# A change to a kernel

A Trainium2 kernel in raw Bass. Each change is traced through the code before it is run; then its result is given, and at the end why.

## The inputs

From the reference program:

~~~python
kernel_name = 'mk_seq_preln_d1_jaxref_r2_9c740d'
~~~

The reference program's inputs, by name, type and shape:

~~~text
L0_attn_x: float32 [8, 1024, 512]
L0_attn_W_DQ: float32 [512, 128]
L0_attn_W_UQ: float32 [128, 512]
L0_attn_W_QR: float32 [128, 256]
L0_attn_W_DKV: float32 [512, 128]
L0_attn_W_UK: float32 [128, 512]
L0_attn_W_UV: float32 [128, 512]
L0_attn_W_KR: float32 [512, 16]
L0_attn_W_O: float32 [512, 512]
L0_ffn_w_gate: float32 [1408, 512]
L0_ffn_w_up: float32 [1408, 512]
L0_ffn_w_down: float32 [512, 1408]
~~~

## The kernel

This version passes the check below. Parts that the changes do not touch are left out, as marked.

~~~python
from contextlib import ExitStack
import numpy as np
import concourse.bass as bass
from concourse import mybir
F32 = mybir.dt.float32
F32R = mybir.dt.float32r
I32 = mybir.dt.int32
ALU = mybir.AluOpType
ACT = mybir.ActivationFunctionType
AX_X = mybir.AxisListType.X
P = 128
BANK = 512
S = 1024
D = 512
HEADS, DH, DR = 16, 32, 16
LAT = 128
DC = D // P
NI = 4
GROUPS = HEADS // NI
F = 1408
FC = F // P
# ... lines 22 to 70 left out
class Front:
    def __init__(self, nc, ctx, t):
        def sb(name, shape, dt=F32):
            return ctx.enter_context(nc.sbuf_tensor("sb_" + name, shape, dt, side="right"))
        def sem(name):
            return ctx.enter_context(nc.semaphore(name))
        self.kq_raw = sb("kq_raw", [P, 2, S])
        self.qr = sb("qr0", [P, S], F32R)
        self.kr_hi, self.kr_lo = (sb(f"kr_{x}0", [P, S], F32R) for x in ("hi", "lo"))
# ... lines 80 to 120 left out
def projections(nc, t, B, front):
    with ExitStack() as ctx:
        def sb(name, shape, dt=F32):
            return ctx.enter_context(nc.sbuf_tensor("sb_" + name, shape, dt))
        def sem(name):
            return ctx.enter_context(nc.semaphore(name))
        O_LAT, O_KR, O_UQ, O_UK, O_UV, O_QR = 0, 1024, 1536, 2048, 2560, 3072
        NW = O_QR + 256
        ring = [ctx.enter_context(nc.psum_tensor(f"p1_ring{i}", [P, 2, BANK], F32)) for i in range(RING1)]
# ... lines 130 to 136 left out
        xin = sb("xin", [P, 2, 2, D])
        xhat = sb("xhat", [P, 2, 2, D])
# ... lines 139 to 212 left out
        def is_last(b):
            return isinstance(b, int) and b == B - 1
        block = ctx.enter_context(nc.Block())
        @block.sync
        def _(sp):
# ... lines 218 to 240 left out
            def load_first_group(b, half):
                if isinstance(b, int) and (b, half) == (B - 2, 0):
# ... lines 243 to 245 left out
                if isinstance(b, int) and (b, half) == (B - 2, 1):
                    front.load_queries(sp, 0, front.loaded[0], front.qr)
                    front.load_key(sp, 0, 0, front.loaded[0], front.kr_hi)
                if isinstance(b, int) and (b, half) == (B - 1, 0):
                    front.load_key(sp, 1, 0, front.loaded[0], front.kr_lo)
                    front.load_values(sp, 0, front.loaded[0], front.v)
            def body(n, b, half, last):
                def load_ahead(u):
                    if not (is_last(b) or half == 1 and isinstance(b, int) and b == B - 2):
# ... lines 255 to 281 left out
        def _(pool):
# ... lines 283 to 285 left out
            def inverse_deviation(m):
                pool.wait_ge(s_stat, m * 10 + 10)
                if not (isinstance(m, int) and m == 0):
# ... lines 289 to 299 left out
            def body(n, b, half, last):
                for k, name in enumerate(("KR", "R")):
                    if name == "KR":
                        a, b_ = turned_kr[:, 0, :], turned_kr[:, 1, :]
                        hi, lo = kr_out[0:DR, half, 0, :], kr_out[0:DR, half, 1, :]
                    else:
                        a, b_ = turned[:, 0], turned[:, 1]
                        hi, lo = r_out[:, half, 0], r_out[:, half, 1]
# ... lines 308 to 310 left out
                    pool.tensor_tensor(lo, a, hi, ALU.subtract).then_inc(rope_lo, 1)
# ... lines 312 to 315 left out
        def _(act):
# ... lines 317 to 327 left out
            def round_x(u, number, ring_slot):
                act.wait_ge(ps_ready, number + 1)
                src = ring[ring_slot][:].rearrange("p s (c q) -> p s c q", c=DC)
                dst = xt_hi[:, :, u * 256:(u + 1) * 256].rearrange("p c (s q) -> p s c q", s=2)
                for s in range(2):
                    i = act.copy(dst[:, s], src[:, s])
                i.then_inc(act_hi, 1)
            act.sem_inc(act_free, len(FREED_BY_ACT))
            for u in range(2):
                round_x(u, u, u)
# ... lines 338 to 341 left out
            def body(n, b, half, last):
                units = units_of(last)
                act.wait_ge(stored[half], b * STORES1 + STORES1)
                for name in units:
                    number = unit(n, units.index(name))
                    ps = ring[slot(units, name)]
                    if name[0] == "C":
                        act.wait_ge(ps_ready, number + 1)
                        act.copy(c_hi[:, int(name[1])], ps[:, 0]).then_inc(act_hi, 1)
                    elif name[0] == "X":
                        round_x(int(name[1]), number, slot(units, name))
                    elif name[0] in "KQ" and name != "KR":
                        k, m = "KQ".index(name[0]), int(name[1])
                        act.wait_ge(ps_ready, number + 1)
                        act.copy(kq_out[:, half, k, 2 * m:2 * m + 2, :], ps[:]).then_inc(act_free, 1)
                    elif name[0] == "V":
                        m = int(name[1])
                        act.wait_ge(ps_ready, number + 1)
# ... lines 360 to 372 left out
        def _(dve):
# ... lines 374 to 377 left out
            def row_stats(m):
# ... lines 379 to 387 left out
                if not (isinstance(m, int) and m == 0):
# ... lines 389 to 391 left out
            def rest_of_x(u, where, hi_count, free_count):
                dve.wait_ge(act_hi, hi_count)
                src = ring[where][:].rearrange("p s (c q) -> p s c q", c=DC)
                dst = xt_lo[:, :, u * 256:(u + 1) * 256].rearrange("p c (s q) -> p s c q", s=2)
                hi = xt_hi[:, :, u * 256:(u + 1) * 256].rearrange("p c (s q) -> p s c q", s=2)
                for s in range(2):
                    i = dve.tensor_tensor(dst[:, s], src[:, s], hi[:, s].bitcast(F32), ALU.subtract)
                i.then_inc(dve_free, 1)
                if u == 1:
                    own(dve, dve_free, free_count)
                    dve.sem_inc(xt_done, 1)
# ... lines 403 to 415 left out
            for u in range(2):
                rest_of_x(u, u, u + 1, len(FREED_BY_DVE))
# ... lines 418 to 438 left out
            def body(n, b, half, last):
                units = units_of(last)
                his = [u for u in HI1 if u in units]
                for name in units:
                    number = unit(n, units.index(name))
                    ps = ring[slot(units, name)]
# ... lines 445 to 451 left out
                    elif name == "KR":
                        pos = slice(half * BANK, (half + 1) * BANK)
                        dve.wait_ge(ps_ready, number + 1)
# ... lines 455 to 458 left out
                    elif name == "R":
                        pos = slice(half * BANK, (half + 1) * BANK)
                        dve.wait_ge(ps_ready, number + 1)
# ... lines 462 to 468 left out
                    elif name[0] == "X":
                        rest_of_x(int(name[1]), slot(units, name), hi_count,
# ... lines 471 to 480 left out
        def _(pe):
            pe.wait_ge(s_id, 16)
            def transposes(m, u, number, where):
                pe.wait_ge(xin_free, m * 2 + u + 1)
                for s in range(2):
                    for c in range(DC):
                        i = pe.transpose(ring[where][:, s, c * P:(c + 1) * P], xhat[:, u, s, c * P:(c + 1) * P], ident[:])
# ... lines 488 to 497 left out
            def body(n, b, half, last):
                units = units_of(last)
                for place, name in enumerate(units):
                    number = unit(n, place)
                    ps = ring[slot(units, name)]
# ... lines 503 to 507 left out
                    if name[0] == "X":
                        transposes(n + 1, int(name[1]), number, slot(units, name))
# ... lines 510 to 517 left out
                    elif name == "KR":
                        pe.wait_ge(s_wlo, 2)
                        i = three(ps[:, 0, :], [(w(O_KR + c * P), xt[c]) for c in range(DC)])
                    elif name[0] in "KQ":
                        if name in ("K0", "Q0") and not (last and name == "Q0"):
                            (freed_last if last else freed)(pe, n, "C0" if name == "K0" else "C1")
                        off, c = (O_UK, ckv) if name[0] == "K" else (O_UQ, cq)
                        for s in range(2):
                            i = three(ps[:, s, :], [(w(off + (2 * int(name[1]) + s) * P), c)])
                    elif name == "R":
                        if last:
                            freed_last(pe, n, "C1")
                        for k in range(2):
                            i = three(ps[:, k, :], [(w(O_QR + k * P), cq)])
                    else:
                        for s in range(2):
                            tok = slice((2 * int(name[1]) + s) * P, (2 * int(name[1]) + s + 1) * P)
                            i = three(ps[:, s, :], [((ckv[0][:, tok], ckv[1][:, tok]),
                                                     (w_hi[:, O_UV:O_QR], w_lo[:, O_UV:O_QR]))])
                    i.then_inc(ps_ready, 1)
            pe.wait_ge(s_wlo, 1)
            blocks(pe, body)
RING2 = 3
PROBS = 6
HALF = S // BANK
STEPS = [(half, j, max(0, P * (j - 4 * half))) for half in range(HALF) for j in range(4 * half + 4)]
NS = len(STEPS)
LOADS2 = 4 * 16
SUMS = [(4, 5), (6, 7)]
TOTAL_STEP = NS - 1
WARM_UP = 32
TOTAL = "total"
DENOMS = [0, 1, 2, 3, 8, 9, 10, 11, TOTAL]
DENOMS_AT = {3: [0], 4: [1], 5: [2], 6: [3], 9: [8], 11: [9]}
DENOMS_NEXT = [10, 11, TOTAL]
# ... lines 553 to 562 stand in the diff
class Ahead:
    def __init__(self, nc, ctx, t):
        def sb(name, shape, dt=F32):
            return ctx.enter_context(nc.sbuf_tensor("sb_" + name, shape, dt))
        def sem(name):
            return ctx.enter_context(nc.semaphore(name))
        self.ident = sb("ident3", [P, P])
        self.x1 = sb("x1", [P, 4, D])
        self.at_in = sb("at_in", [P, 2, GROUPS, P])
        self.x_in = sb("x_in", [P, 2, D])
        self.inv_in = sb("inv_in", [P, GROUPS, P])
        self.chunk = sb("chunk", [P, CHUNK])
        self.stage = sb("stage", [P, PREP_SLOTS, D])
        self.wo_hi, self.wo_lo = (sb(f"wo_{x}", [P, GROUPS, D], F32R) for x in ("hi", "lo"))
        self.at_hi, self.at_lo = (sb(f"at_{x}", [P, GROUPS, P], F32R) for x in ("hi", "lo"))
        self.in_loaded = [sem(f"in_loaded{i}") for i in range(2)]
        self.loads = [sem(f"prep_loaded{i}") for i in range(PREP_SLOTS + LATE_SLOTS)]
        self.pv_done = sem("pv_done")
        self.denoms_done = sem("denoms_done")
        self.ps_od = ctx.enter_context(nc.psum_tensor("ps_od", [P, 2, BANK], F32))
        self.s_id = sem("prep_ident")
        self.s_wo = sem("prep_wo")
        self.s_wo_hi = sem("prep_wo_hi")
        self.s_wo_lo = sem("prep_wo_lo")
        self.inv_loaded = sem("inv_loaded")
        self.at_divided = sem("at_divided")
        self.chunk_loaded = sem("chunk_loaded")
        self.chunk_inverted = sem("chunk_inverted")
        self.chunk_stored = sem("chunk_stored")
        self.at_rounded = sem("at_rounded")
        self.at_rest = sem("at_rest")
        self.at_v = t["at"].rearrange("(b g) p (j q) -> b j p g q", g=GROUPS, q=P)
        self.x_v = t["x"].rearrange("b (j p) d -> b j p d", p=P)
        self.dn, self.dinv = t["dn"], t["dinv"]
        self.inv_v = t["dinv"].rearrange("a p c -> (a p c)").rearrange("(b g i j q) -> b j i g q", g=GROUPS, i=NI, q=P,
# ... lines 598 to 604 stand in the diff
        b, j = (b + 1, j - TILES) if j >= TILES else (b, j)
        sp.dma_start(self.at_in[:, i], self.at_v[b, j]).then_inc(self.in_loaded[i], 16)
        sp.dma_start(self.x_in[:, i, :], self.x_v[b, j]).then_inc(self.in_loaded[i], 16)
    def load_inverse(self, sp, b, j):
        b, j = (b + 1, j - TILES) if j >= TILES else (b, j)
        for i in range(NI):
            sp.dma_start(self.inv_in[i * DH:(i + 1) * DH],
                         self.inv_v[b, j, i].unsqueeze(0).to_broadcast([DH, GROUPS, P])).then_inc(self.inv_loaded, 16)
    def divide_tile(self, pool, i, inverses, loads):
        pool.wait_ge(self.in_loaded[i], loads)
        pool.wait_ge(self.inv_loaded, inverses)
        at = self.at_in[:, i]
        pool.tensor_tensor(at, at, self.inv_in[:], ALU.mult).then_inc(self.at_divided, 1)
    def load_chunk(self, sp, a):
        sp.dma_start(self.chunk[:], self.dn[a]).then_inc(self.chunk_loaded, 16)
    def invert_chunk(self, dve):
        dve.reciprocal(self.chunk[:], self.chunk[:]).then_inc(self.chunk_inverted, 1)
    def store_chunk(self, sp, a):
        sp.dma_start(self.dinv[a], self.chunk[:]).then_inc(self.chunk_stored, 16)
    def load_job(self, sp, n, to):
        m, r, a, w = self.jobs[n]
        sp.dma_start(to[:, 0:w], self.mats[m][r * P:(r + 1) * P, a:a + w]).then_inc(self.loads[slot_of(n)], 16)
def attention(nc, t, B, front, ahead):
    with ExitStack() as ctx:
        def sb(name, shape, dt=F32):
            return ctx.enter_context(nc.sbuf_tensor("sb_" + name, shape, dt))
        def sem(name):
            return ctx.enter_context(nc.semaphore(name))
        scores = [ctx.enter_context(nc.psum_tensor(f"scores{i}", [P, 2, BANK], F32)) for i in range(RING2)]
        ps_o, ps_d = ahead.ps_od[:, 0, :], ahead.ps_od[:, 1, :]
# ... lines 635 to 704 left out
        def _(sp):
# ... lines 706 to 720 left out
            def store(it2, s, half):
                sp.wait_ge(o_free, half_no(it2, s, half) + 2)
                sp.dma_start(t["at"][it2 * 2 + s, :, half * BANK:(half + 1) * BANK],
# ... lines 724 to 735 left out
            def body(it2, s, first, last):
                if not first:
# ... lines 738 to 741 left out
                if s == 1 and not (isinstance(it2, int) and it2 == 0):
# ... lines 743 to 746 left out
                if not (isinstance(it2, int) and it2 == G2 - 1):
                    load_raw(it2 + 1, s)
                if last:
# ... lines 750 to 757 left out
                    for n in range(PREP_SLOTS):
# ... lines 759 to 762 left out
                if s == 1 and not (isinstance(it2, int) and it2 == 0):
                    sp.wait_ge(ahead.chunk_inverted, it2)
                    ahead.store_chunk(sp, it2 - 1)
                if s == 0:
                    if not (isinstance(it2, int) and it2 == G2 - 1):
# ... lines 768 to 781 left out
        def _(act):
# ... lines 783 to 793 left out
            def exponentials(it2, s, k, first, between=None):
                number = step_no(it2, s, k)
                off = STEPS[k][2]
                if first and PROBS - 2 <= k < PROBS:
                    act.wait_ge(front.stored[k - (PROBS - 2)], half_stored)
                act.wait_ge(pv_done, number + 1)
                if k >= PROBS and k - PROBS in DENOMS:
                    act.wait_ge(denoms_done, denom_no(it2, s, DENOMS.index(k - PROBS) + 1))
                if k < PROBS and k - PROBS + NS in DENOMS and not first:
                    act.wait_ge(denoms_done, denom_no(*preceding(it2, s), DENOMS.index(k - PROBS + NS) + 1))
                for n, x in enumerate(SUMS):
                    if k - PROBS in x:
                        act.wait_ge(summed, sums(it2, s, n + 1))
                    if k - PROBS + NS in x and not first:
                        act.wait_ge(summed, sums(*preceding(it2, s), n + 1))
                for pair in range(2):
                    act.wait_ge(sc_ready, number * 2 + (pair + 1))
# ... lines 811 to 826 left out
            def body(it2, s, first, last):
                for k in range(NS):
                    between = None
                    if k == 0 and not first:
# ... lines 831 to 833 left out
                    if k + 1 < NS:
                        exponentials(it2, s, k + 1, first, between)
                    elif not last:
                        exponentials(*following(it2, s), 0, False)
                    if k == 0 and not first:
# ... lines 839 to 855 left out
        def _(dve):
            dve.wait_ge(s_cst, 3)
            def clip(it2, s, k):
                number = step_no(it2, s, k)
                half, j, off = STEPS[k]
                dve.wait_ge(sc_free, number * 2 + (2 + RING2))
# ... lines 862 to 873 left out
            def add_up(it2, s, n, pair, first):
                a, b = SUMS[n]
                own(dve, clipped, step_no(it2, s, b) + 1)
                if not first:
# ... lines 878 to 897 left out
            def body(it2, s, first, last):
# ... lines 899 to 902 left out
                for k in range(NS):
                    if k + 1 < NS:
                        clip(it2, s, k + 1)
                    elif not last:
# ... lines 907 to 911 left out
                    elif k == 3 and s == 1:
# ... lines 913 to 917 left out
                    elif k == 1 and s == 0:
# ... lines 919 to 921 left out
                    elif k == 4 and s == 1:
# ... lines 923 to 927 left out
                    elif k == 2 and s == 0:
                        own(dve, w_scaled, scaled + 2)
                        dve.reciprocal(w_inv[:], w_scale[:]).then_inc(w_scaled, 1)
                    elif k == 10 and s == 1:
# ... lines 932 to 935 left out
                    elif k == 3:
# ... lines 937 to 940 left out
                    elif k == 4:
                        if not last:
                            rest_of_raw(*following(it2, s), 1)
                    elif k == 5:
                        add_up(it2, s, 0, 0, first)
                    elif k == 6:
                        add_up(it2, s, 0, 1, first)
                    elif k == 7:
                        add_up(it2, s, 1, 0, first)
                    elif k == 8:
                        add_up(it2, s, 1, 1, first)
                    elif k == 9:
                        add_sums(it2, s, 0)
                        if s == 1 and not (isinstance(it2, int) and it2 == 0):
                            dve.wait_ge(ahead.chunk_loaded, it2 * 16)
                            ahead.invert_chunk(dve)
                    elif k == 10:
                        add_sums(it2, s, 1)
                    elif k == 11 and s == 0:
                        own(dve, w_scaled, scaled + 4)
                        if first:
# ... lines 962 to 964 left out
                    elif k == 11:
# ... lines 966 to 971 left out
        def _(pe):
# ... lines 973 to 976 left out
            def score(it2, s, k):
                number = step_no(it2, s, k)
# ... lines 979 to 985 left out
                pe.wait_ge(sc_free, number * 2 + 2)
                for n, (key, query) in enumerate(rounds):
                    for i in range(NI):
                        rows = slice(DH * i, DH * i + DH)
                        mm = pe.matmul(scores[(2 * k + i // 2) % RING2][:, i % 2, off:BANK], key[s][rows, keys],
                                       query[s][rows, queries], start=(n == 0), stop=(n == len(rounds) - 1))
                        if n == len(rounds) - 1 and i % 2 == 1:
                            mm.then_inc(sc_ready, 1)
            def weigh(it2, s, k):
                number = step_no(it2, s, k)
                half, j, off = STEPS[k]
                pe.wait_ge(clipped, number + 1)
# ... lines 998 to 1000 left out
                for i in range(NI):
                    rows = slice(DH * i, DH * i + DH)
                    mm = pe.matmul(ps_o[rows, off:BANK], v_sb[s][:, j, rows], probs(k)[:, i, off:BANK],
# ... lines 1004 to 1022 left out
            def body(it2, s, first, last):
                for k in range(NS):
                    if k + 1 < NS:
                        score(it2, s, k + 1)
                    elif not last:
# ... lines 1028 to 1030 left out
                    elif not first:
# ... lines 1032 to 1040 left out
RING3 = 4
UNITS3 = ["WO", "HT0", "G0", "HT1", "G1", "G2", "XT", "DN"]
# ... lines 1043 to 1048 left out
PREP_SLOTS = 7
GATE_JOBS = 2 * FC
SLICES = [(0, 512), (512, 1024), (1024, F)]
HT_CHUNKS = [(0, 8), (8, FC)]
X_STEPS = 1 + SCALES_STEPS + 1 + ROUND_STEPS + 1
def feed_forward(nc, t, B, ahead):
    with ExitStack() as ctx:
        def sb(name, shape, dt=F32):
            return ctx.enter_context(nc.sbuf_tensor("sb_" + name, shape, dt))
        def sem(name):
            return ctx.enter_context(nc.semaphore(name))
        ring = [ctx.enter_context(nc.psum_tensor(f"p3_ring{i}", [P, 2, BANK], F32)) for i in range(RING3 - 1)]
        ring.append(ahead.ps_od)
# ... lines 1062 to 1064 left out
        wg_hi, wg_lo = (sb(f"wg_{x}", [P, 2, DC, F], F32R) for x in ("hi", "lo"))
        wd_hi, wd_lo = (sb(f"wd_{x}", [P, FC, D], F32R) for x in ("hi", "lo"))
        tiles = B * S // P
        bodies = tiles // UNROLL3
        xq = sb("xq", [P, D])
        x_big = sb("x_big", [P, D])
        tmp = sb("fp4_tmp", [P, D])
        xt_hi, xt_lo = (sb(f"xq_{x}", [P, DC, P], F32R) for x in ("hi", "lo"))
# ... lines 1073 to 1076 left out
        ht_hi, ht_lo = (sb(f"ht_{x}", [P, FC, P], F32R) for x in ("hi", "lo"))
# ... lines 1078 to 1082 left out
        x_amax, x_scale, x_inv = (sb(f"x_{n}", [P, D // QB]) for n in ("amax", "scale", "inv"))
# ... lines 1084 to 1090 left out
        ps_free = sem("p3_ps_free")
# ... lines 1092 to 1106 left out
        def flags(q, r):
            return (isinstance(q, int) and q * UNROLL3 + r == 0,
                    isinstance(q, int) and q * UNROLL3 + r == tiles - 1)
        def exists(q, r):
            return not isinstance(q, int) or 0 <= q * UNROLL3 + r < tiles
        def place(q, r, name):
            i = q * UNROLL3 + r if isinstance(q, int) else None
# ... lines 1114 to 1120 left out
        def number(q, r, name):
            return q * (len(UNITS3) * UNROLL3) + place(q, r, name)
        def where(q, r, name):
            return place(q, r, name) % RING3
        def count(q, r, each, plus=0):
            return q * (UNROLL3 * each) + (r * each + plus)
        def iterations(eng, body):
            def four(q):
                for r in range(UNROLL3):
                    body(q, r)
            four(0)
            if bodies > 2:
                with eng.Fori(1, bodies - 1, 1) as q:
                    four(q)
            four(bodies - 1)
        def h_slot(r, s):
            return (3 * r + s) % 2
        last_dn = t["dn"].rearrange("a p c -> (a p c)").rearrange("(g i q) -> g i q", i=NI, q=S)[B * GROUPS - 1, :, BANK:S]
        out_v = t["out"].rearrange("b (j p) d -> b j p d", p=P)
        jobs = ahead.jobs
        turned = sem("prep_turned")
        hi = sem("prep_hi")
        lo = sem("prep_lo")
        def split_at(n):
            m, r, a, w = jobs[n]
            if m < 2:
                return (wg_hi[:, m, :, r * P:(r + 1) * P], wg_lo[:, m, :, r * P:(r + 1) * P])
            c = slice(a // P, (a + w) // P)
            return (wd_hi[:, c, r * P:(r + 1) * P], wd_lo[:, c, r * P:(r + 1) * P])
        def slot(n):
            i = slot_of(n)
            if i < PREP_SLOTS:
                return stage[:, i]
# ... lines 1154 to 1160 stand in the diff
        @block.sync
        def _(sp):
            def store(b, j):
                q, r = b * HALF + j // UNROLL3, j % UNROLL3
                sp.wait_ge(ps_free, number(q, r + 1, "DN") + RING3 + 1)
                sp.sem_inc(result_seen, 1)
                b, j = (b - 1, j + TILES) if j < 0 else (b, j)
                sp.dma_start(out_v[b, j], x1[:, r % 4, :]).then_inc(stored[r % 4], 16)
            for n in range(PREP_SLOTS, len(jobs)):
                earlier = [m for m in range(n) if slot_of(m) == slot_of(n)]
# ... lines 1171 to 1177 stand in the diff
                    sp.dma_start(last_dn, last_d[0:P:DH, :]).then_inc(last_stored, 16)
            sp.wait_ge(ps_free, number(0, -1, "WO") + RING3 + 1)
            sp.wait_ge(last_stored, 32)
            ahead.load_chunk(sp, 2 * B - 1)
            ahead.load_tile(sp, 0, 2)
            sp.wait_ge(ahead.at_divided, 2)
            ahead.load_inverse(sp, 0, 2)
            def body(b, j):
                q, r = b * HALF + j // UNROLL3, j % UNROLL3
                if exists(q, r + 3):
                    sp.wait_ge(ps_free, number(q, r, "WO") + RING3 + 1)
                    ahead.load_tile(sp, b, j + 3)
                if exists(q, r - 1):
                    store(b, j - 1)
                if exists(q, r + 3):
                    sp.wait_ge(ahead.at_divided, count(q, r, 1, 3))
                    ahead.load_inverse(sp, b, j + 3)
                if isinstance(b, int) and (b, j) == (0, 1):
                    sp.wait_ge(ahead.chunk_inverted, 2 * B)
                    ahead.store_chunk(sp, 2 * B - 1)
                if isinstance(b, int) and (b, j) == (0, 2):
                    sp.wait_ge(ahead.chunk_stored, 16 * (2 * B + 2))
            for j in range(TILES):
                body(0, j)
            if B > 2:
                with sp.Fori(1, B - 1, 1) as b:
                    for j in range(TILES):
                        body(b, j)
            if B > 1:
# ... lines 1207 to 1209 left out
            for i in range(4):
                sp.wait_ge(stored[i], 16 * (bodies + 1))
        @block.gpsimd
        def _(pool):
            pool.memset(mhalf[:], -0.5).then_inc(s_rstd, 1)
            pool.wait_ge(s_rstd, 1)
            for i in range(4):
                pool.sem_inc(stored[i], 16)
            def divide(q, r):
                ahead.divide_tile(pool, r % 2, count(q, r, 16 * NI, 16 * NI), count(q, r // 2 * 2, 16, 32))
            def rest_of_attention(q, r):
                pool.wait_ge(at_rounded, count(q, r, 1, 1))
                pool.tensor_tensor(at_lo[:], at_in[:, r % 2], at_hi[:].bitcast(F32), ALU.subtract).then_inc(at_rest, 1)
            def inverse_deviation(q, r):
                pool.wait_ge(ln_steps, count(q, r, 3, 3))
                pool.tensor_tensor(rstd[:], vareps[:], mhalf[:], ALU.pow).then_inc(s_rstd, 1)
            def hidden_y(q, r, s):
                a, b = SLICES[s]
                x = blocks_of(h[:, a:b])
                pool.wait_ge(h_scaled, count(q, r, 3 * SCALES_STEPS, (s + 1) * SCALES_STEPS))
                pool.tensor_tensor(x, x, spread(h_inv[:, a // QB:b // QB], (b - a) // QB), ALU.mult).then_inc(h_y, 1)
            def hidden_q(q, r, s):
                a, b = SLICES[s]
                x = blocks_of(h[:, a:b])
                pool.wait_ge(h_round, count(q, r, 3 * ROUND_STEPS, (s + 1) * ROUND_STEPS))
                pool.tensor_tensor(x, x, spread(h_scale[:, a // QB:b // QB], (b - a) // QB), ALU.mult).then_inc(h_q, 1)
            divide(0, 1)
            inverse_deviation(0, 0)
            rest_of_attention(0, 1)
# ... lines 1239 to 1247 stand in the diff
                hidden_q(q, r, 0)
                hidden_y(q, r, 2)
                hidden_q(q, r, 1)
                hidden_q(q, r, 2)
            iterations(pool, body)
        @block.scalar
        def _(act):
            def round_attention(q, r):
                act.wait_ge(ahead.at_divided, count(q, r, 1, 1))
                if exists(q, r - 1):
                    act.wait_ge(ps_ready, number(q, r - 2, "WO") + 1)
                act.copy(at_hi[:], at_in[:, r % 2]).then_inc(at_rounded, 1)
            def magic_x(q, r):
                act.wait_ge(x_chain, count(q, r, X_STEPS, 1 + SCALES_STEPS + 1))
                act.mul(x_big[:], xq[:], MAGIC).then_inc(x_magic, 1)
            def magic_h(q, r, s):
                a, b = SLICES[s]
                act.wait_ge(h_y, count(q, r, 3, s + 1))
                if not (flags(q, r)[0] and s < 2):
                    act.wait_ge(h_round, count(q, r, 3 * ROUND_STEPS, (s - 1) * ROUND_STEPS))
                act.mul(h_big[:, h_slot(r, s), 0:b - a], h[:, a:b], MAGIC).then_inc(h_magic, 1)
            def silu_of(q, r, s):
                a, b = SLICES[s]
                act.wait_ge(ps_ready, number(q, r, f"G{s}") + 1)
                if not (flags(q, r)[0] and s < 2):
                    before = number(q, r, "G0") if s == 2 else number(q, r - 1, f"G{s + 1}")
                    act.wait_ge(ps_free, before + RING3 + 1)
                act.activation(silu[:, h_slot(r, s), 0:b - a], ring[where(q, r, f"G{s}")][:, 0, 0:b - a],
                               ACT.Silu).then_inc(silu_done, 1)
            def round_x(q, r, it):
                act.wait_ge(ps_ready, number(*it, "XT") + 1)
                act.copy(xt_hi[:], ring[where(*it, "XT")][:, 0, :].rearrange("p (c q) -> p c q", c=DC)).then_inc(x_hi, 1)
            def round_hidden(q, r, j):
                a, b = HT_CHUNKS[j]
                name = f"HT{j}"
                act.wait_ge(ps_ready, number(q, r, name) + 1)
                src = ring[where(q, r, name)][:].rearrange("p s (c q) -> p (s c) q", q=P)
                act.copy(ht_hi[:, a:b], src[:, 0:b - a]).then_inc(ht_rounded, 1)
            def round_job(n):
                act.wait_ge(turned, n + 1)
                act.copy(split_at(n)[0], job_out(n)).then_inc(hi, 1)
# ... lines 1289 to 1324 stand in the diff
                magic_h(q, r, 1)
                if exists(q, r + 1):
                    round_x(q, r + 1, (q, r))
                magic_h(q, r, 2)
            iterations(act, body)
            for j in range(2):
                round_hidden(bodies - 1, UNROLL3, j)
        @block.vector
        def _(dve):
            dve.sem_inc(ps_free, RING3)
            def read_out(q, r, name):
                dve.wait_ge(ps_ready, number(q, r, name) + 1)
                return ring[where(q, r, name)]
            def residual(q, r, it):
                ps = read_out(*it, "WO")
                dve.wait_ge(stored[r % 4], count(q, r // 4 * 4, 4, 16))
                dve.wait_ge(in_loaded[r % 2], count(q, r // 2 * 2, 16, 32))
                x = x1[:, r % 4, :]
                dve.tensor_tensor(x, ps[:, 0, :], x_in[:, r % 2, :], ALU.add).then_inc(ps_free, 1)
                own(dve, ps_free, number(*it, "WO") + RING3 + 1)
                dve.bn_stats(stats[:], x).then_inc(ln_steps, 1)
                own(dve, ln_steps, count(q, r, 3, 1))
                dve.sem_inc(stats_seen, 1)
                dve.bn_aggr(moments[:], stats[:]).then_inc(ln_steps, 1)
                own(dve, ln_steps, count(q, r, 3, 2))
                dve.tensor_scalar(vareps[:], moments[:, 1:2], LN_EPS, None, ALU.add).then_inc(ln_steps, 1)
            def x_to_y(q, r):
                n = count(q, r, X_STEPS)
                dve.wait_ge(s_rstd, count(q, r, 1, 2))
# ... lines 1354 to 1359 left out
                dve.tensor_tensor(x, x, spread(x_inv[:], D // QB), ALU.mult).then_inc(x_chain, 1)
            def x_to_q(q, r):
# ... lines 1362 to 1366 left out
                dve.tensor_tensor(x, x, spread(x_scale[:], D // QB), ALU.mult).then_inc(x_chain, 1)
            def rest_of_x(q, r, it):
                dve.wait_ge(x_hi, count(q, r, 1, 1))
                dve.tensor_tensor(xt_lo[:], ring[where(*it, "XT")][:, 0, :].rearrange("p (c q) -> p c q", c=DC),
                                  xt_hi[:].bitcast(F32), ALU.subtract).then_inc(ps_free, 1)
            def hidden(q, r, s):
                a, b = SLICES[s]
                ps = ring[where(q, r, f"G{s}")]
                dve.wait_ge(silu_done, count(q, r, 3, s + 1))
                dve.tensor_tensor(h[:, a:b], ps[:, 1, 0:b - a], silu[:, h_slot(r, s), 0:b - a],
                                  ALU.mult).then_inc(ps_free, 1)
                own(dve, ps_free, number(q, r, f"G{s}") + RING3 + 1)
                n = slice(a // QB, b // QB)
                fp4_scales(dve, h[:, a:b], h_amax[:, n], h_scale[:, n], h_inv[:, n], h_scaled,
                           count(q, r, 3 * SCALES_STEPS, s * SCALES_STEPS))
            def round_hidden(q, r, s):
                a, b = SLICES[s]
                dve.wait_ge(h_magic, count(q, r, 3, s + 1))
                fp4_round(dve, h[:, a:b], h_big[:, h_slot(r, s), 0:b - a], tmp[:, 0:b - a], h_round,
                          count(q, r, 3 * ROUND_STEPS, s * ROUND_STEPS))
            def rest_of_hidden(q, r, j):
                a, b = HT_CHUNKS[j]
                dve.wait_ge(ht_rounded, count(q, r - 1, 2, j + 1))
                src = ring[where(q, r, f"HT{j}")][:].rearrange("p s (c q) -> p (s c) q", q=P)
                dve.tensor_tensor(ht_lo[:, a:b], src[:, 0:b - a], ht_hi[:, a:b].bitcast(F32),
                                  ALU.subtract).then_inc(ps_free, 1)
            def result(q, r):
                ps = read_out(q, r + 1, "DN")
                x = x1[:, r % 4, :]
                dve.tensor_tensor(x, ps[:, 0, :], x, ALU.add).then_inc(ps_free, 1)
            def rest_of_job(n):
                d_hi, d_lo = split_at(n)
# ... lines 1399 to 1415 stand in the diff
                if following:
                    residual(q, r + 1, (q, r))
# ... lines 1418 to 1443 stand in the diff
                    rest_of_x(q, r + 1, (q, r))
                round_hidden(q, r, 2)
                if exists(q, r - 1):
                    result(q, r - 1)
                if first:
                    dve.wait_ge(ahead.chunk_loaded, 16 * 2 * B)
                    ahead.invert_chunk(dve)
            iterations(dve, body)
            for j in range(2):
                rest_of_hidden(bodies - 1, UNROLL3, j)
            result(bodies - 1, 3)
        @block.tensor
        def _(pe):
            def start(q, r, name):
                pe.wait_ge(ps_free, number(q, r, name) + 1)
                return ring[where(q, r, name)]
            PASSES = ((0, 0), (0, 1), (1, 0))
            def project(q, r, it):
                ps = start(*it, "WO")
                pe.wait_ge(at_rest, count(q, r, 1, 1))
                at, wo = (at_hi, at_lo), (wo_hi, wo_lo)
                for g in range(GROUPS):
                    for a, b in PASSES:
                        i = pe.matmul(ps[:, 0, :], at[a][:, g, :], wo[b][:, g, :], start=(g == 0 and a == b == 0),
                                      stop=(g == GROUPS - 1 and a == 1))
                i.then_inc(ps_ready, 1)
            def gate_up(q, r, s):
                a0, b0 = SLICES[s]
# ... lines 1472 to 1485 stand in the diff
                i.then_inc(ps_ready, 1)
            def turn_x(q, r, it):
                ps = start(*it, "XT")
                pe.wait_ge(x_chain, count(q, r, X_STEPS, X_STEPS))
                for c in range(DC):
                    i = pe.transpose(ps[:, 0, c * P:(c + 1) * P], xq[:, c * P:(c + 1) * P], ident[:])
                i.then_inc(ps_ready, 1)
            def turn_hidden(q, r, j):
                a, b = HT_CHUNKS[j]
                ps = start(q, r, f"HT{j}")
                pe.wait_ge(h_q, count(q, r - 1, 3, 2 + j))
                for c in range(a, b):
                    e = c - a
                    i = pe.transpose(ps[:, e // 4, (e % 4) * P:(e % 4 + 1) * P], h[:, c * P:(c + 1) * P], ident[:])
                i.then_inc(ps_ready, 1)
            def down(q, r):
                ps = start(q, r + 1, "DN")
                pe.wait_ge(ps_free, number(q, r + 1, "HT1") + RING3 + 1)
                ht, wd = (ht_hi, ht_lo), (wd_hi, wd_lo)
                for c in range(FC):
                    for a, b in PASSES:
                        i = pe.matmul(ps[:, 0, :], ht[a][:, c, :], wd[b][:, c, :], start=(c == 0 and a == b == 0),
                                      stop=(c == FC - 1 and a == 1))
                i.then_inc(ps_ready, 1)
# ... lines 1510 to 1517 stand in the diff
                    pe.wait_ge(d_copied, 1)
                for c in range(w // P):
                    i = pe.transpose(job_bank(n)[:, c * P:(c + 1) * P], slot(n)[:, c * P:(c + 1) * P], ident[:])
# ... lines 1521 to 1533 stand in the diff
                    project(q, r + 1, (q, r))
                for s in range(3):
                    if s < 2 and exists(q, r - 1):
                        turn_hidden(q, r, s)
                    gate_up(q, r, s)
                if following:
                    turn_x(q, r + 1, (q, r))
                if exists(q, r - 1):
                    down(q, r - 1)
            iterations(pe, body)
            for j in range(2):
                turn_hidden(bodies - 1, UNROLL3, j)
            down(bodies - 1, 3)
def latent_attention_block(nc, x, w_dq, w_uq, w_qr, w_dkv, w_uk, w_uv, w_kr, w_o, w_all, ident, rope, out):
    B = x.shape[0]
    def scratch(name, shape):
        return nc.dram_tensor(name, shape, F32, kind="Internal").ap()
    t = dict(x=x, W_DQ=w_dq, W_UQ=w_uq, W_QR=w_qr, W_DKV=w_dkv, W_UK=w_uk, W_UV=w_uv, W_KR=w_kr, W_O=w_o,
             w_all=w_all, ident=ident, rope=rope, out=out,
             kq=scratch("kq", (2, B * HEADS, DH, S)), rq=scratch("rq", (B * HEADS, 2, DR, S)),
             kr=scratch("kr", (2, 2 * B, DR, S)), v=scratch("v", (B * GROUPS, S, P)),
             at=scratch("at", (B * GROUPS, P, S)), dn=scratch("dn", (2 * B, P, CHUNK)),
             dinv=scratch("dinv", (2 * B, P, CHUNK)), wq_all=scratch("wq_all", w_all.shape))
    with ExitStack() as ctx:
        with ExitStack() as front_ctx:
            front = Front(nc, front_ctx, t)
            projections(nc, t, B, front)
            ahead = Ahead(nc, ctx, t)
            attention(nc, t, B, front, ahead)
# ... lines 1563 to 1584 left out
~~~

## The check

Each version is built for the chip and then run in the instruction-level simulator with its race detector on. The run must end, and the outputs must be finite and agree with the reference within bounds. A version can fail by a data race, a semaphore race, a deadlock, NaN or inf, wrong values, a read of memory that it has not written, or a refusal by the build. The simulator fills memory that was never written with NaN and refuses most reads of bytes that still belong to an earlier tile.

## Change 1, to the kernel above

~~~diff
--- before.py
+++ after.py
@@ -553,10 +553,12 @@
 DENOMS_HALF = 4
 DENOM_STEP = 6
 LATE_SLOTS = 4
-FIRST_LATE = 28
-LATE = {28: 7, 29: 8, 30: 9, 31: 10, 32: 2, 33: 1}
+FIRST_LATE = 16
+ALONE = 10
+AMONG = [(ALONE, 16), (16, 26), (26, 34)]
+NEEDED = [8, 16, 22]
 def slot_of(n):
-    return LATE[n] if n >= FIRST_LATE else n % PREP_SLOTS
+    return PREP_SLOTS + n % LATE_SLOTS if n >= FIRST_LATE else n % PREP_SLOTS
 def used_in(n):
     return sum(slot_of(m) == slot_of(n) for m in range(n))
 CHUNK = 2 * NI * S // P
@@ -598,7 +600,7 @@
                                                                       j=TILES)
         self.mats = [t["wq_all"].rearrange("a b c -> (a b c)")[m * F * D:(m + 1) * F * D]
                      .rearrange("(r c) -> r c", c=(D, D, F)[m]) for m in range(3)]
-        self.jobs = [(m, r, 0, D) for m in range(2) for r in range(FC)]
+        self.jobs = [(m, r, 0, D) for rows in (range(4), range(4, 8), range(8, FC)) for m in range(2) for r in rows]
         self.jobs += [(2, r, a, b - a) for r in range(DC) for a, b in SLICES]
     def load_tile(self, sp, b, j):
         i = j % 2
@@ -1154,7 +1156,7 @@
             late = (ht_hi, ht_lo)[(i - PREP_SLOTS) // 2].bitcast(F32)[:].rearrange("p c q -> p (c q)")
             return late[:, (i % 2) * D:(i % 2 + 1) * D]
         def job_bank(n):
-            return ring[n % RING3 if n < GATE_JOBS else 1 + n % 2][:, 1]
+            return ring[n % RING3 if n < ALONE else 1 + n % 2 if n < AMONG[2][0] else 2 + n % 2][:, 1]
         def job_out(n):
             return job_bank(n)[:, 0:jobs[n][3]].rearrange("p (c q) -> p c q", q=P)
         block = ctx.enter_context(nc.Block())
@@ -1171,7 +1173,7 @@
                 if earlier:
                     sp.wait_ge(turned, earlier[-1] + 1)
                 ahead.load_job(sp, n, slot(n))
-                if n == 11:
+                if n == 9:
                     sp.wait_ge(o_copied, 1)
                     sp.dma_start(t["at"][B * GROUPS - 1, :, BANK:S], last_o[:]).then_inc(last_stored, 16)
                     sp.wait_ge(d_copied, 1)
@@ -1239,9 +1241,12 @@
             def body(q, r):
                 if exists(q, r + 1):
                     inverse_deviation(q, r + 1)
+                if flags(q, r)[0]:
+                    hidden_y(q, r, 0)
                 if exists(q, r + 2):
                     divide(q, r + 2)
-                hidden_y(q, r, 0)
+                if not flags(q, r)[0]:
+                    hidden_y(q, r, 0)
                 if exists(q, r + 2):
                     rest_of_attention(q, r + 2)
                 hidden_y(q, r, 1)
@@ -1289,36 +1294,38 @@
             act.wait_ge(ahead.pv_done, all_weighed)
             act.wait_ge(ahead.denoms_done, all_denoms)
             act.copy(last_d[:], ring[3][:, 1]).then_inc(d_copied, 1)
-            for n in range(GATE_JOBS):
+            for n in range(ALONE):
                 round_job(n)
                 if n == 0:
                     act.copy(last_o[:], ring[3][:, 0]).then_inc(o_copied, 1)
                 if n == 5:
                     round_attention(0, 1)
-                if n == 8:
+                if n == 6:
                     magic_x(0, 0)
-                if n == 15:
-                    round_x(0, 0, (0, -1))
+            round_x(0, 0, (0, -1))
             def body(q, r):
                 first = flags(q, r)[0]
                 if exists(q, r - 1):
                     round_hidden(q, r, 0)
                 if first:
-                    for n in range(GATE_JOBS, 25):
+                    for n in range(ALONE, 14):
                         round_job(n)
                 if exists(q, r + 1):
                     magic_x(q, r + 1)
                 if first:
-                    for n in range(25, FIRST_LATE):
+                    for n in range(14, AMONG[1][0]):
                         round_job(n)
                 silu_of(q, r, 0)
                 if exists(q, r - 1):
                     round_hidden(q, r, 1)
                 if first:
-                    for n in range(FIRST_LATE, len(jobs)):
+                    for n in range(*AMONG[1]):
                         round_job(n)
                 silu_of(q, r, 1)
                 magic_h(q, r, 0)
+                if first:
+                    for n in range(*AMONG[2]):
+                        round_job(n)
                 if exists(q, r + 2):
                     round_attention(q, r + 2)
                 silu_of(q, r, 2)
@@ -1399,17 +1406,16 @@
                 dve.wait_ge(hi, n + 1)
                 dve.tensor_tensor(d_lo, job_out(n), d_hi.bitcast(F32), ALU.subtract).then_inc(lo, 1)
             dve.tensor_tensor(at_lo[:], at_in[:, 0], at_hi[:].bitcast(F32), ALU.subtract).then_inc(at_rest, 1)
-            for n in range(GATE_JOBS):
+            for n in range(ALONE):
                 rest_of_job(n)
                 if n == 3:
                     residual(0, 0, (0, -1))
                 if n == 5:
                     dve.wait_ge(last_stored, 32)
                     x_to_y(0, 0)
-                if n == 9:
+                if n == 7:
                     x_to_q(0, 0)
-                if n == 17:
-                    rest_of_x(0, 0, (0, -1))
+            rest_of_x(0, 0, (0, -1))
             def body(q, r):
                 following = exists(q, r + 1)
                 first = flags(q, r)[0]
@@ -1418,26 +1424,32 @@
                 if exists(q, r - 1):
                     rest_of_hidden(q, r, 0)
                 if first:
-                    for n in range(GATE_JOBS, 24):
+                    for n in range(ALONE, 13):
                         rest_of_job(n)
                 if following:
                     x_to_y(q, r + 1)
                 if first:
-                    for n in range(24, FIRST_LATE):
+                    for n in range(13, AMONG[1][0]):
                         rest_of_job(n)
                 hidden(q, r, 0)
                 if first:
-                    for n in range(FIRST_LATE, 30):
+                    for n in range(AMONG[1][0], 19):
                         rest_of_job(n)
                 if following:
                     x_to_q(q, r + 1)
                 if exists(q, r - 1):
                     rest_of_hidden(q, r, 1)
                 if first:
-                    for n in range(30, len(jobs)):
+                    for n in range(19, AMONG[2][0]):
                         rest_of_job(n)
                 hidden(q, r, 1)
+                if first:
+                    for n in range(AMONG[2][0], 28):
+                        rest_of_job(n)
                 round_hidden(q, r, 0)
+                if first:
+                    for n in range(28, len(jobs)):
+                        rest_of_job(n)
                 hidden(q, r, 2)
                 round_hidden(q, r, 1)
                 if following:
@@ -1472,14 +1484,18 @@
                 ps = start(q, r, f"G{s}")
                 if s == 0:
                     pe.wait_ge(ps_free, number(q, r - 1, "XT") + RING3 + 1)
-                if flags(q, r)[0] and s == 2:
+                if flags(q, r)[0]:
+                    pe.wait_ge(lo, AMONG[2][0] if s == 2 else NEEDED[s])
+                if isinstance(q, int) and (q, r, s) == (0, 1, 1):
                     pe.wait_ge(lo, len(jobs))
                 xt, wg = (xt_hi, xt_lo), (wg_hi, wg_lo)
                 for c in range(DC):
                     for a, b in PASSES:
                         at = 3 * c + PASSES.index((a, b))
-                        if flags(q, r)[0] and s < 2 and at % 2 == 0:
-                            turn_weights(GATE_JOBS + 6 * s + at // 2)
+                        if flags(q, r)[0] and s == 0 and at % 2 == 0:
+                            turn_weights(AMONG[0][0] + at // 2)
+                        if flags(q, r)[0] and s > 0 and at < AMONG[s][1] - AMONG[s][0]:
+                            turn_weights(AMONG[s][0] + at)
                         for m in range(2):
                             i = pe.matmul(ps[:, m, 0:b0 - a0], xt[a][:, c, :], wg[b][:, m, c, a0:b0],
                                           start=(c == 0 and a == b == 0), stop=(c == DC - 1 and a == 1))
@@ -1510,8 +1526,10 @@
             def turn_weights(n):
                 w = jobs[n][3]
                 pe.wait_ge(ahead.loads[slot_of(n)], 16 * (used_in(n) + 1))
-                if n >= GATE_JOBS:
-                    pe.wait_ge(lo, max(GATE_JOBS, n - 1))
+                if n == AMONG[2][0] + 1:
+                    pe.wait_ge(ps_free, number(0, 0, "G0") + RING3 + 1)
+                elif n >= ALONE:
+                    pe.wait_ge(lo, max(ALONE, n - 1) if n != AMONG[2][0] else n)
                 elif n >= RING3:
                     pe.wait_ge(lo, n - RING3 + 1)
                 elif n == RING3 - 1:
@@ -1521,13 +1539,11 @@
                 i.then_inc(turned, 1)
             pe.wait_ge(ahead.s_id, 16)
             pe.wait_ge(ahead.s_wo_lo, GROUPS)
-            for n in range(GATE_JOBS):
+            for n in range(ALONE):
                 turn_weights(n)
                 if n == 3:
                     project(0, 0, (0, -1))
-                if n == 13:
-                    turn_x(0, 0, (0, -1))
-            pe.wait_ge(lo, GATE_JOBS)
+            turn_x(0, 0, (0, -1))
             def body(q, r):
                 following = exists(q, r + 1)
                 if following:
~~~

### Trace

1. Hunks in order.
- Constants: `FIRST_LATE` 28→16, `ALONE`=10, `AMONG`, `NEEDED`; `slot_of` puts jobs from 16 on in slots 7..10.
- `self.jobs`: gate and up rows interleaved as 0-3, 4-7, 8-10.
- `job_bank`: rings n%4 below 10, 1+n%2 below 26, 2+n%2 after, always half 1.
- SP: the last `at`/denominator stores move from n==11 to n==9.
- Pool: the first `hidden_y(0,0,0)` goes ahead of `divide(0,2)`.
- Act, DVE: jobs redistributed over prologue and first body; `magic_x`, `x_to_q`, `round_x`, `rest_of_x` moved.
- PE: new `lo` waits in `gate_up`, new interleaving, new waits in `turn_weights`, `pe.wait_ge(lo, GATE_JOBS)` gone.

2. Job numbers. Rows 0-3 give n=0..7 (m=0 then m=1), rows 4-7 give 8..15, rows 8-10 give 16..21, and 4×3 down jobs give 22..33, so 34 in all. G0 reads columns 0..511, jobs 0..7: `NEEDED[0]`=8. G1 reads 512..1023, jobs 8..15: 16. G2 reads 1024..1407, jobs 16..21, and waits `lo` ≥ 26. DVE raises `lo` only after `hi`, so both halves are written. `wg_hi[:, m, :, r * P:(r + 1) * P]` keeps the later writes in other columns.

3. Does every job get turned once? Prologue 0..9. G0: at=0,2,..,10 gives 10..15. G1: at=0..9 gives 16..25. G2: at=0..7 gives 26..33. Act: 0..9, 10..13, 14..15, 16..25, 26..33. DVE: 0..9, 10..12, 13..15, 16..18, 19..25, 26..27, 28..33. All three match in order.

4. Slots. 16→7, 17→8, 18→9, 19→10, 20→7, up to 33→8. Slots 7 and 8 lie in `ht_hi` columns 512..1023 and 0..511; 9 and 10 in `ht_lo`. Each row of those tensors has 11×128=1408 words, so they fit. Job 20 is loaded after `turned` ≥ 17, job 33 after 30. PE waits `loads[slot] ≥ 16*(used_in+1)`, with one load of a slot in flight. `round_hidden` first writes `ht_hi` after Act passed job 33's `turned`, and `rest_of_hidden` first writes `ht_lo` after DVE passed job 33. Closed.

5. Do the late loads now start too soon? Job 16 follows job 15, which waits `turned` ≥ 9. Job 8 waits `lo` ≥ 5, so Act has passed `pv_done` and `denoms_done`. It does not imply `last_stored` 32, as DVE waits for that after job 5. The definitions of `last_o` and `last_d` are left out. The printed guard before `x_to_y(0, 0)` protects an x-side buffer; nothing printed places them in `ht_hi` or `ht_lo`.

6. Ring numbers. `place` is partly left out, but `ps_free` counts units in DVE order: WO0=0, XT0=1, WO1=2, G0=3, G1=4, G2=5, XT1=6, then WO=7, HT0=8, G0=9, HT1=10, G1=11, matching eight units per tile. With four rings, G0 of tile 0 is in ring 3, G1 in ring 0, G2 in ring 1, XT1 in ring 2.

7. PSUM against the units. G0 writes ring 3 both halves; jobs 3 and 7 used half 1, and `lo` ≥ 8 covers them. Half 0 held `last_o`: `lo` ≥ 8 passes DVE's `last_stored` wait, which follows `o_copied`. G1 in ring 0 follows job 8 (`lo` ≥ 16). G2 in ring 1 follows job 24 (`lo` ≥ 26). XT0 in ring 1 and WO1 in ring 2 use half 0, while jobs use half 1: separate 2 KiB banks, which the Trainium skill's PSUM page counts as separate for collisions and for the zero region.

8. Job against job. Job 10, ring 1, waits `lo` ≥ 10, past job 9 in ring 1. Job 11, ring 2, waits 10. Job 12 waits 11, past job 10. Job 26, ring 2, waits 26, past job 25 in ring 2. Job 27, ring 3, waits `ps_free` ≥ 3+4+1=8: four initial, then WO0, XT0, WO1, G0, so DVE has read G0's half 1. Job 28 waits 27, job 29 waits 28. Closed.

9. Second tile. WO2 (7) takes ring 3 half 0 after `ps_free` ≥ 8; jobs use half 1 there. HT0 takes ring 0, free of jobs. G0(0,1) takes ring 1, whose last job is 24. HT1 holds three chunks, ring 2 half 0 only. G1(0,1) takes ring 3 both halves, whose last job is 33; the wait at `(q, r, s) == (0, 1, 1)` demands `lo` ≥ 34. `down(0, 0)` follows, so wd is complete too.

10. Prologue cycle? PE turns 0..9 needing at most `lo` ≥ 6. SP at n==9 has waited only `turned` ≥ 3, then `o_copied` and `d_copied`, both met by Act around job 0. DVE after job 5 waits `last_stored`, then runs `x_to_y`. Act after job 6 waits for that in `magic_x`; DVE's job 6 has its `hi` already, DVE's job 7 needs Act past `magic_x`, whose source `x_to_y` lies earlier on DVE. `x_to_q` after job 7 has `x_magic`. `turn_x` then runs, and `round_x` and `rest_of_x` follow. Pool's `rest_of_attention(0, 1)` meets Act at n==5. No cycle.

11. First body, G0. DVE does `residual(0, 1)`, jobs 10..12, `x_to_y(0, 1)`; Act does 10..13 then `magic_x(0, 1)`. DVE's job 12 needs Act at 12 only, and `x_to_y` waits on Pool's `inverse_deviation(0, 1)`, fed by `residual`. Jobs 13..15 follow on DVE, 14..15 on Act. PE ends G0 after job 15, whose wait is `lo` ≥ 14. Act's silu 0 and DVE's `hidden(0)` follow.

12. Does SP hold up the pool into a cycle? SP finishes its loads only at `turned` ≥ 30, inside G2, and only then issues `load_tile(0, 2)`; `divide(0, 2)` waits for it. Turn 29 needs `lo` ≥ 28, so Act must pass `magic_h(0, 0, 0)`, needing `h_y` ≥ 1. With `divide` first on Pool that would close a circle; the moved `hidden_y(q, r, 0)` precedes it and needs only `hidden(0)` on DVE. `round_hidden(0)` before DVE's job 28 needs `h_magic` 1, already issued. Jobs 30..33 go on, SP loads the tile and the inverse, Pool divides, Act's `round_attention(0, 2)` and Pool's `rest_of_attention` proceed, then `hidden_y(1)` releases `magic_h(1)`. `hidden(2)` on DVE waits only on silu 2. Open to the end, no cycle.

13. DVE's last wait, `chunk_loaded` 32B, is met after SP's loop; SP's own waits there are `ps_free` ≥ 5 and `last_stored`, both earlier. `at_in[:, 0]` is overwritten after WO0 is freed, past its readers.

14. Weighing. The riskiest access is job 27's transpose into ring 3 half 1, closed by the `ps_free` ≥ 8 wait; the riskiest order is Pool's, closed by the moved `hidden_y`. The unseen home of `last_o` and `last_d` is the remaining doubt. The forecast is a pass.

Verdict before the run: it passes the check (chance of passing: 82 in 100).

### Result

The version passed the check. It also gave the right result on a Trainium2 chip.

## Why change 1 passed

A near version deadlocked:

~~~text
DeadlockException: Deadlock detected!
simulate(): machine quiescent with 38 timeline(s) still parked — deadlock:
  core 0 I-5820: parked on SemWait { wait: SyncWait { sync_type: semaphore, id: 204, ant_name: Some("prep_turned"), wait_mode: sem_ge_imm, wait_value: Some(29), wait_reg: None }, receive_overhead_ns: 0 }
  core 0 I-6381: parked on SemWait { wait: SyncWait { sync_type: semaphore, id: 135, ant_name: Some("in_loaded0"), wait_mode: sem_ge_imm, wait_value: Some(64), wait_reg: None }, receive_overhead_ns: 8 }
[cut]
~~~

From that version to this one:

~~~diff
--- before.py
+++ after.py
@@ -1242,7 +1242,10 @@
                 if exists(q, r + 1):
                     inverse_deviation(q, r + 1)
+                if flags(q, r)[0]:
+                    hidden_y(q, r, 0)
                 if exists(q, r + 2):
                     divide(q, r + 2)
-                hidden_y(q, r, 0)
+                if not flags(q, r)[0]:
+                    hidden_y(q, r, 0)
                 if exists(q, r + 2):
                     rest_of_attention(q, r + 2)
~~~

The likeliest break is a wait cycle in the first body, because jobs 26 to 33 are now rounded by Act after `magic_h(q, r, 0)`, which waits for `h_y` ≥ 1. In the kernel before the change Act rounded every job before that call.

PE's job 28 waits for `lo` ≥ 27, so job 26 must be rounded by Act and finished by DVE. SP loads job 32 into job 28's slot only at `turned` ≥ 29, and issues `load_tile(0, 2)` only after all the loads. With `divide(0, 2)` first, Pool waits for that tile: `h_y` stays 0, Act stays at `magic_h`, job 28 is not turned and SP stays put.

The near version's message fits. `in_loaded0` ≥ 64 is `count(0, 2, 16, 32)`, Pool's divide of tile 2. `prep_turned` ≥ 29 is likely SP's wait for job 32. The message names no engine and is cut, so Act's place in the cycle comes from the code.

Here `if flags(q, r)[0]:` runs `hidden_y(q, r, 0)` before the divide. It needs only DVE's `hidden(0)`, so Act goes on, jobs 28 to 33 are turned and SP reaches the tile load. The deciding rule comes from the code: each engine's instructions here stand behind the waits ahead of them in its stream, and no circle of such waits may close.

The trace in hindsight. The forecast was right. Step 12 decided it: it found the same circle through `load_tile(0, 2)`, `turned`, `magic_h(0, 0, 0)` and `divide(0, 2)`, and named the moved `hidden_y` as what opens it. It followed job 29, where the near version likely stopped one job earlier, at job 28; both lie behind the same call. Steps 6 to 9 rest partly on `place`, which is left out in part. Step 5's doubt about where `last_o` and `last_d` live also rests on left-out lines; the pass, with the race detector on, shows no race there in the simulator.

To carry over. When weight jobs are moved behind another unit's work on one engine, follow the buffer reuse they hold up through the loading queue to every engine that waits for that queue's later loads.
